# A change to a kernel

A Trainium2 kernel in raw Bass. Each change is traced through the code before it is run; then its result is given, and at the end why.

## The inputs

From the reference program:

~~~python
kernel_name = 'mk_conv_preact_d4_conv_nchw128_r2_f963cf'
~~~

The reference program's inputs, by name, type and shape:

~~~text
x: float32 [16, 64, 64, 64]
L0_conv_experts: float32 [4, 64, 64, 3, 3]
L0_conv_bias: float32 [4, 64]
L0_conv_w1: float32 [32, 64]
L0_conv_b1: float32 [32]
L0_conv_w2: float32 [4, 32]
L0_conv_b2: float32 [4]
L1_conv_w_d: float32 [64, 64, 9]
L1_conv_b_d: float32 [64]
L1_conv_w_u: float32 [64, 64, 9]
L1_conv_b_u: float32 [64]
L1_conv_w_r: float32 [64, 64, 9]
L1_conv_b_r: float32 [64]
L1_conv_w_l: float32 [64, 64, 9]
L1_conv_b_l: float32 [64]
L2_conv_qk_w: float32 [128, 64]
L2_conv_qk_b: float32 [128]
L2_conv_lepe_w: float32 [64, 1, 3, 3]
L2_conv_lepe_b: float32 [64]
L3_conv_w_d: float32 [64, 64, 9]
L3_conv_b_d: float32 [64]
L3_conv_w_u: float32 [64, 64, 9]
L3_conv_b_u: float32 [64]
L3_conv_w_r: float32 [64, 64, 9]
L3_conv_b_r: float32 [64]
L3_conv_w_l: float32 [64, 64, 9]
L3_conv_b_l: float32 [64]
~~~

## The kernel

This version passes the check below. Parts that the changes do not touch are left out, as marked.

~~~python
from contextlib import ExitStack
import concourse.bass as bass
from concourse import mybir
P = 128
B, C, H, W = 16, 64, 64, 64
HALF = 64
J = 32
GROUPS = 32
KTAPS = 9
NBLK = 5
NB = B // 2
PADJ = 2
STEPS = 63
# ... lines 14 to 19 left out
def semaphores(nc, ctx, tag):
    taken = []
    def sem(name):
        taken.append(nc.alloc_semaphore(name=f"{tag}_{name}"))
        return taken[-1]
    def clear():
        nc.clear_and_free_semaphores(taken)
# ... lines 27 to 48 stand in the diff
    pads_ready = sem("pads_ready")
    row_b_ready = [sem(f"row_b_ready{p}") for p in range(2)]
    conv_done = [sem(f"conv_done{p}") for p in range(2)]
# ... lines 52 to 172 stand in the diff
CH = 4
CB = J // CH
WP = W + 2
KE = 4
HID = 32
# ... lines 178 to 182 left out
class Chain:
    def __init__(self, eng, sem):
        self.eng, self.sem, self.count, self.offset = eng, sem, 0, 0
    def step(self, instruction):
        instruction.then_inc(self.sem, 1)
        self.count += 1
        self.eng.wait_ge(self.sem, self.offset + self.count)
    def carry(self, pause):
        self.eng.tensor_tensor(pause, pause, pause, ALU.mult).then_inc(self.sem, 1)
# ... lines 192 to 205 left out
def newton_rsqrt(eng, chain, out, guess, half_var, one_half, tmp, ready):
    for i in range(3):
        chain.step(eng.tensor_tensor(tmp, guess, guess, ALU.mult))
        chain.step(eng.tensor_tensor(tmp, tmp, half_var, ALU.mult))
        chain.step(eng.tensor_tensor(tmp, one_half, tmp, ALU.subtract))
        if i < 2:
            chain.step(eng.tensor_tensor(guess, guess, tmp, ALU.mult))
    eng.tensor_tensor(out, guess, tmp, ALU.mult).then_inc(ready, 1)
def rsqrt_guess(nc, chain, guess, half, var):
    chain.step(nc.vector.tensor_scalar(half.bitcast(I32), var.bitcast(I32), 1, None, ALU.logical_shift_right))
    chain.step(nc.vector.tensor_scalar(var, var, 0.5, None, ALU.mult))
    return nc.vector.tensor_scalar(guess.bitcast(I32), half.bitcast(I32), -1.0, float(0x5f3759df), ALU.mult, ALU.add)
def dyn_conv(nc, ctx, S, x_in, x1_out, experts, bias_k, w1, b1, w2, b2, group_avg):
    def sb(name, shape, dt=F32):
# ... lines 220 to 226 stand in the diff
    w_mix = sb("w_mix", [P, 2 * 3, P])
    w_hi = sb("w_hi", [P, 2 * 3, P], F32R)
    w_lo = sb("w_lo", [P, 2 * 3, P], F32R)
    avg = sb("avg", [P, P])
    ones = sb("ones", [HID, P])
    w1s = sb("w1s", [P, HID])
    zeros = sb("zeros", [P, W])
# ... lines 234 to 246 left out
    conv = [ctx.enter_context(nc.psum_tensor(f"dc_conv{u}", [P, 512], F32)) for u in range(2)]
# ... lines 248 to 253 left out
    xn_ready, hi_ready, lo_ready = sem("xn_ready"), sem("hi_ready"), sem("lo_ready")
    conv_done, evac_done, w_ready = sem("conv_done"), sem("evac_done"), sem("w_ready")
# ... lines 256 to 258 left out
    logit_done, logit_ready, prob_ready = sem("logit_done"), sem("logit_ready"), sem("prob_ready")
    dve_step, pool_step = sem("dve_step"), sem("pool_step")
    RES, INP, BOTH = slice(0, 1), slice(1, 2), slice(0, 2)
    def chunk(t, q):
# ... lines 263 to 269 stand in the diff
        return INP if isinstance(n, int) and n == 0 else RES if isinstance(n, int) and n == B - 1 else BOTH
    def walk(eng, sample, chain=None, per_turn=0):
        sample(0, 0)
        sample(0, 1)
        with eng.Fori(0, TURNS) as t:
# ... lines 275 to 282 left out
    with nc.Block() as block:
        @block.sync
        def _(sp):
            def load(n, u):
                for half in range(2):
                    sp.dma_start(raw[u][half * HALF:(half + 1) * HALF, :, :],
                                 x_in[bass.ds(n, 1), :, :, half, :].rearrange("a c i w -> (a c) i w")
                                 ).then_inc(raw_in[u], 16)
            def store(n, u):
                sp.wait_ge(evac_done, n * CH + CH)
                sp.dma_start(x1_out[bass.ds(n, 1), :, :].rearrange("a p f -> (a p) f"),
                             raw[u][:, :, :].rearrange("p i w -> p (i w)")).then_inc(x1_stored, 16)
            for n in range(PER):
                load(n, n)
            with sp.Fori(0, B // PER - 1) as t:
                for u in range(PER):
                    n = t * PER + u
                    store(n, u)
                    sp.wait_ge(x1_stored, n * 16 + 16)
                    sp.wait_ge(s_done, n * 4 + 4)
                    load(n + PER, u)
            for n in range(B - PER, B):
                store(n, n % PER)
            sp.wait_ge(x1_stored, 16 * B)
        @block.gpsimd
        def _(pool):
            pool.dma_start(avg[:, :], group_avg).then_inc(consts_in, 16)
            for half in range(2):
                pool.dma_start(w1s[half * HALF:(half + 1) * HALF, :], w1).then_inc(consts_in, 16)
                pool.dma_start(bks[half * HALF:(half + 1) * HALF, :], bias_k).then_inc(consts_in, 16)
            pool.dma_start(b1s, b1.rearrange("(c a) -> c a", a=1)).then_inc(consts_in, 16)
            pool.dma_start(w2s, w2).then_inc(consts_in, 16)
            pool.dma_start(b2s, b2.rearrange("(a k) -> a k", a=1).to_broadcast([P, KE])).then_inc(consts_in, 16)
            chain = Chain(pool, pool_step)
            def rstd(r, parity, c):
                pool.wait_ge(var_ready, r + 1)
                newton_rsqrt(nc.gpsimd, chain, affine[parity][:, 0, c], guess[:, c], var[:, c], three_halves[:, c], sq_pool[:, c], rstd_ready)
# ... lines 320 to 326 stand in the diff
                low(n, 0)
                low(n, 1)
                rstd(n + 1, k % 2, cols(n))
                low(n, 2)
                low(n, 3)
            pool.wait_ge(set_up, 7)
            rstd(0, 1, INP)
            walk(pool, sample, chain, PER * NEWTON_STEPS)
            rstd(B + 1, 0, RES)
        @block.scalar
        def _(act):
            act.wait_ge(ex_zeroed, 1)
            for m, pi, po, kh in ((0, 0, 0, 1), (0, 0, 1, 0), (0, 1, 0, 2), (0, 1, 1, 1), (1, 0, 1, 2), (1, 1, 0, 0)):
                for k in range(KE):
                    act.dma_start(ex[pi * HALF:(pi + 1) * HALF, k, 3 * m:3 * m + 3, po * C:(po + 1) * C],
                                   experts[:, k, kh, :, :]).then_inc(ex_in, 16)
            def normalise(t, k, q):
                n, u, x = t * PER + k, q % 2, raw[k % PER]
                scale, shift = affine[(k + 1) % 2][:, 0, INP], affine[(k + 1) % 2][:, 1, INP]
                ev, od = slice(0, HALF), slice(HALF, P)
                act.wait_ge(affine_ready, n + 1)
                wait_from(act, lo_ready, n * CH + (q - 1))
# ... lines 349 to 360 stand in the diff
                nc.scalar.activation(h, hid_ps, ACT.Relu, bias=b1s, scale=0.5).then_inc(h_ready, 1)
            def exps(m):
                act.wait_ge(logit_ready, m + 1)
                nc.scalar.activation(prob, logit, ACT.Exp, accum_out=total).then_inc(prob_ready, 1)
            def to_slot(n, u, parity, round_):
                act.wait_ge(affine_ready, round_ + 1)
                for pw in range(2):
                    dst, src, scale, shift = slot_move(n, u, parity, 1, pw)
                    nc.scalar.activation(dst, src, ACT.Identity, bias=shift, scale=scale).then_inc(s_done, 1)
            def sample(t, k):
                n = t * PER + k
                first, last = isinstance(n, int) and n == 0, isinstance(n, int) and n == B - 1
# ... lines 373 to 390 left out
        def _(pe):
# ... lines 392 to 400 left out
            def products_high(n, q, m):
                g, u = n * CH + q, q % 2
                if m == 0:
                    pe.wait_ge(hi_ready, g + 1)
                    wait_from(pe, evac_done, g - 1)
                    if q == 0:
                        pe.wait_ge(w_ready, n + 1)
# ... lines 408 to 411 left out
            def products_low(n, q):
                g, u = n * CH + q, q % 2
                pe.wait_ge(lo_ready, g + 1)
# ... lines 415 to 418 left out
                mm.then_inc(conv_done, 1)
# ... lines 420 to 447 left out
        def _(dve):
# ... lines 449 to 458 left out
            def squares(c):
                chain.step(nc.vector.tensor_tensor(sq[:, c], mv[:, c, 0], mv[:, c, 0], ALU.mult))
                nc.vector.tensor_copy(me[:, c, 0], mv[:, c, 0])
                nc.vector.tensor_tensor(me[:, c, 1], sq[:, c], mv[:, c, 1], ALU.add).then_inc(me_ready, 1)
# ... lines 463 to 469 left out
            def group_affine(r, parity, c):
                dve.wait_ge(rstd_ready, r + 1)
                nc.vector.scalar_tensor_tensor(out=affine[parity][:, 1, c], in0=gs[:, c, 0], scalar=-1.0,
                                               in1=affine[parity][:, 0, c], op0=ALU.mult,
                                               op1=ALU.mult).then_inc(affine_ready, 1)
                dve.wait_ge(affine_ready, r + 1)
            def gate_mean(parity):
                nc.vector.tensor_scalar(gmean, mv[:, INP, 0], affine[parity][:, 0, INP], affine[parity][:, 1, INP],
                                        ALU.mult, ALU.add).then_inc(gmean_ready, 1)
            def to_slot(n, u, parity):
                for pw in range(2):
                    dst, src, scale, shift = slot_move(n, u, parity, 0, pw)
                    nc.vector.tensor_scalar(dst, src, scale, shift, ALU.mult, ALU.add).then_inc(s_done, 1)
            def gate_hidden(m):
                dve.wait_ge(h_ready, m + 1)
                nc.vector.tensor_scalar(w2h, w2s, h, None, ALU.mult).then_inc(w2h_ready, 1)
            def softmax_in(m):
# ... lines 487 to 489 left out
                nc.vector.tensor_scalar(logit, logit, top, None, ALU.subtract).then_inc(logit_ready, 1)
# ... lines 491 to 494 left out
            def mix(m, k):
                if k == 0:
                    added = nc.vector.tensor_scalar(w_mix[:, :, :], ex[:, 0, :, :], alpha[:, 0:1], None, ALU.mult)
                else:
                    chain.wait_for(marks["mix"])
                    added = nc.vector.scalar_tensor_tensor(out=w_mix[:, :, :], in0=ex[:, k, :, :], scalar=alpha[:, k:k + 1],
                                                           in1=w_mix[:, :, :], op0=ALU.mult, op1=ALU.add)
                marks["mix"] = chain.mark(added)
            def split_weights(m):
                wait_from(dve, conv_done, m * CH)
                chain.wait_for(marks["mix"])
                chain.step(nc.vector.tensor_copy(w_hi[:, :, :], w_mix[:, :, :]))
                nc.vector.tensor_tensor(w_lo[:, :, :], w_mix[:, :, :], w_hi[:, :, :].bitcast(F32),
                                        ALU.subtract).then_inc(w_ready, 1)
            def split_chunk(n, q):
# ... lines 510 to 516 stand in the diff
                nc.vector.scalar_tensor_tensor(out=x, in0=conv[q % 2][:, :], scalar=beff, in1=x,
                                               op0=ALU.add, op1=ALU.add).then_inc(evac_done, 1)
                dve.wait_ge(evac_done, g + 1)
                marks["result"] = chain.mark(nc.vector.bn_stats(bn[:, 0, q, :], x))
            def effective_bias():
                chain.step(nc.vector.tensor_tensor(bprod, bks, alpha, ALU.mult))
                chain.step(nc.vector.reduce_sum(beff, bprod, AX_X))
            def sample(t, k):
                n = t * PER + k
                first, last = isinstance(n, int) and n == 0, isinstance(n, int) and n == B - 1
# ... lines 527 to 599 left out
def attention(nc, ctx, S, x1, x2, x3, consts, cos_k, sin_k, cos_q, sin_q, wqk, bqk, lepe_w, lepe_b):
    def sb(name, shape, dt=F32):
        return ctx.enter_context(nc.sbuf_tensor(f"at_{name}", shape, dt))
    sem = semaphores(nc, ctx, "at")
# ... lines 604 to 669 left out
    def table(which, b):
        return tab_k[:, which, b * 8:(b + 1) * 8, :].unsqueeze(3).to_broadcast([P, 8, J, 2])
# ... lines 672 to 676 left out
        return res[:, :, c * QR:(c + 1) * QR].rearrange("p c h -> p h c")
    def tap_views(t, c, out):
        kh, kw = t
        c0, c1 = (1 if kh == 0 else 0), (C - 1 if kh == 2 else C)
# ... lines 681 to 687 stand in the diff
    last = lambda m: isinstance(m, int) and m == B - 1
    with nc.Block() as block:
        @block.sync
        def _(sp):
            def load_x1(m):
                sp.dma_start(xr[:, :, :].rearrange("p i w -> p (i w)"),
                             x1[bass.ds(m * -1 + (B - 1), 1), :, :].rearrange("a p f -> (a p) f")).then_inc(x1_in, 16)
            def halves(ap, m):
                return [ap[bass.ds(m * -1 + (B - 1), 1)].rearrange("a c h w -> (a c) h w")[:, :, g * J:(g + 1) * J] for g in range(2)]
            def store_x2(m):
                sp.wait_ge(x2_ready, m + 1)
                for half in range(2):
                    sp.dma_start(x2[bass.ds(m * -1 + (B - 1), 1)].rearrange("a c (i q) w -> (a c) q i w", q=2)[:, half],
                                 xr[half * HALF:(half + 1) * HALF, :, :]).then_inc(x2_stored, 16)
            load_x1(0)
            store_x2(0)
            def sample(m):
                before, after = m * 32, m + 1
                if not isinstance(m, int):
                    m = sp.snap(m)
                    before, after = sp.snap(m * 32), sp.snap(m + 1)
                if not last(m):
                    sp.wait_ge(g_ready, after)
                sp.wait_ge(x2_stored, before + 32)
                if not last(m):
                    load_x1(m + 1)
                if not first(m):
                    for q in range(2):
                        sp.wait_ge(x3_stored[q], before)
                    sp.wait_ge(s_done, before)
                for g, src in enumerate(halves(x2, m)):
                    sp.dma_start(res[g * HALF:(g + 1) * HALF, :, :], src).then_inc(res_in, 16)
                if not last(m):
                    store_x2(m + 1)
                sp.wait_ge(out_added, m * 4 + 4)
                for g in range(2):
                    for q in range(2):
                        dst = x3[bass.ds(m * -1 + (B - 1), 1), q * HALF:(q + 1) * HALF, :].rearrange(
                            "a p (i w) -> (a p) i w", i=J)[:, :, g * J:(g + 1) * J]
                        src = res[g * HALF:(g + 1) * HALF, :, :].rearrange("p (i q) w -> p q i w", q=2)[:, q]
                        sp.dma_start(dst, src).then_inc(x3_stored[q], 16)
            walk(sp, sample)
            for q in range(2):
                sp.wait_ge(x3_stored[q], 32 * B)
        @block.gpsimd
        def _(pool):
# ... lines 734 to 740 left out
            for g in range(2):
                part = slice(g * HALF, (g + 1) * HALF)
                pool.dma_start(wq[part, part], wqk[:, 0:W]).then_inc(consts_in, 16)
                pool.dma_start(wk[part, part], wqk[:, W:2 * W]).then_inc(consts_in, 16)
                pool.dma_start(bq[part, :], bqk[0:W].rearrange("(c a) -> c a", a=1)).then_inc(consts_in, 16)
                pool.dma_start(lw[part, :], lepe_w).then_inc(consts_in, 16)
                pool.dma_start(lb[part, :], lepe_b.rearrange("(c a) -> c a", a=1)).then_inc(consts_in, 16)
            pool.dma_start(bk[:, :], bqk[W:2 * W].rearrange("(a k) -> a k", a=1).to_broadcast([P, W])).then_inc(consts_in, 16)
# ... lines 749 to 752 left out
            def to_result(m, c):
# ... lines 754 to 756 left out
                nc.gpsimd.tensor_tensor(res_rows(c), res_rows(c), lepe[c % 2], ALU.add).then_inc(out_added, 1)
# ... lines 758 to 794 left out
        def _(act):
# ... lines 796 to 845 left out
            def to_slot(m):
                act.wait_ge(affine_ready[RES], m + 1)
                for pw in range(2):
                    dst, src, scale, shift = slot_move(m, 1, pw)
# ... lines 850 to 882 left out
        def _(pe):
# ... lines 884 to 936 left out
            def turn_chunk(m, b):
# ... lines 938 to 941 left out
                for i in range(4):
                    row = b * 8 + i * 2
                    mm = nc.tensor.transpose(tk_ps[b % 2][:, i * P:(i + 1) * P], G[:, row:row + 2, :], ident)
                mm.then_inc(tr_done, 1)
            def k_chunk(m, b):
# ... lines 947 to 949 left out
                for i in range(4):
                    row = b * 8 + i * 2
# ... lines 952 to 1018 left out
        def _(dve):
# ... lines 1020 to 1024 left out
            def stats(kind):
# ... lines 1026 to 1031 left out
                nc.vector.tensor_tensor(me[:, c, 1], sq[:, c], mv[:, c, 1], ALU.add).then_inc(me_ready[kind], 1)
            def group_var(kind, r):
# ... lines 1034 to 1036 left out
                chain.step(nc.vector.tensor_tensor(sq[:, c], gs[:, c, 0], gs[:, c, 0], ALU.mult))
                chain.step(nc.vector.scalar_tensor_tensor(out=var[:, c], in0=gs[:, c, 1], scalar=GN_EPS, in1=sq[:, c],
                                                          op0=ALU.add, op1=ALU.subtract))
                rsqrt_guess(nc, chain, guess[:, c], sq[:, c], var[:, c]).then_inc(var_ready[kind], 1)
            def group_affine(kind, r):
                c = slice(kind, kind + 1)
                dve.wait_ge(rstd_ready[kind], r + 1)
                nc.vector.scalar_tensor_tensor(out=affine[:, 1, c], in0=gs[:, c, 0], scalar=-1.0,
                                               in1=affine[:, 0, c], op0=ALU.mult, op1=ALU.mult).then_inc(affine_ready[kind], 1)
# ... lines 1046 to 1052 stand in the diff
                    dve.wait_ge(x2_ready, m + 1)
                part_stats(INP, xr[:, q * 8:(q + 1) * 8, :].rearrange("p i w -> p (i w)"), q)
            def result_stats(m, q):
                if q == 0:
                    dve.wait_ge(out_added, m * 4 + 4)
                part_stats(RES, res[:, q * 16:(q + 1) * 16, :].rearrange("p i w -> p (i w)"), q)
            def to_slot(m):
                group_affine(RES, m)
                dve.wait_ge(affine_ready[RES], m + 1)
                for pw in range(2):
                    dst, src, scale, shift = slot_move(m, 0, pw)
                    nc.vector.tensor_scalar(dst, src, scale, shift, ALU.mult, ALU.add).then_inc(s_done, 8)
            def k_bias(m, b):
# ... lines 1066 to 1068 left out
                nc.vector.tensor_tensor(kt[b % 2][:, :, :], tk_ps[b % 2][:, :].rearrange("p (i j) -> p i j", i=8),
                                        bk[:, :].unsqueeze(1).to_broadcast([P, 8, W]), ALU.add).then_inc(kt_ready, 1)
            def k_elu(m, b):
# ... lines 1072 to 1074 left out
                nc.vector.scalar_tensor_tensor(out=k[:, :, :], in0=ke[b % 2][:, :, :], scalar=1.0, in1=k[:, :, :],
                                               op0=ALU.min, op1=ALU.add).then_inc(kk_ready, 1)
            def k_cos(m, b):
# ... lines 1078 to 1085 left out
                nc.vector.tensor_tensor(pairs(kcs[b % 2][:, :, 0, :]), pairs(k[:, :, :]), table(0, b), ALU.mult).then_inc(kc_ready, 1)
            def q_elu(m, c):
# ... lines 1088 to 1090 left out
                nc.vector.scalar_tensor_tensor(out=q[:, :, :], in0=q[:, :, :], scalar=1.0, in1=qr[c % 2][:, :, :],
                                               op0=ALU.min, op1=ALU.add).then_inc(qq_ready, 1)
# ... lines 1093 to 1098 left out
            def q_scale(m, c):
# ... lines 1100 to 1102 left out
                nc.vector.tensor_tensor(q[:, :, :], q[:, :, :], bank_rows(zb_ps), ALU.mult).then_inc(qz_ready, 1)
            def q_cos(m, c):
                g = m * 4 + c
                dve.wait_ge(qz_ready, g + 1)
                nc.vector.tensor_tensor(qr[c % 2][:, :, :], qe[c % 2][:, :, :], angle(0, c), ALU.mult).then_inc(qc_ready, 1)
            def tap(m, c, i):
# ... lines 1109 to 1115 left out
                done = nc.vector.scalar_tensor_tensor(out=out, in0=x, scalar=w, in1=out, op0=ALU.mult, op1=ALU.add)
                if i < len(DVE_TAPS) - 1:
                    marks["tap"] = chain.mark(done)
                else:
                    done.then_inc(taps_done, 1)
            def lepe_sum(m, c):
# ... lines 1122 to 1124 left out
                nc.vector.tensor_tensor(lepe[c % 2], lepe[c % 2], bank_rows(out_ps[c % 2]), ALU.add).then_inc(lepe_ready, 1)
            def weights(m):
                dve.wait_ge(rot_done, m + 1)
                chain.step(nc.vector.tensor_copy(ks, ks_ps))
                nc.vector.tensor_scalar(km[:, :], mask[:, 0:P:HD], ks, None, ALU.mult).then_inc(km_ready, 1)
# ... lines 1130 to 1225 left out
            for i, t in enumerate(PE_TAPS):
                w = lw[:, 3 * t[0] + t[1]:3 * t[0] + t[1] + 1]
                nc.vector.tensor_scalar(diag[:, i, :], ident, w, None, ALU.mult).then_inc(set_up, 1)
# ... lines 1229 to 1240 left out
def attention_constants():
# ... lines 1242 to 1248 left out
    for d in range(W):
        for out in (d, d + HALF):
            even = d % 2 == 0
# ... lines 1252 to 1267 left out
BUFS = 4
def x3_loads(nc, x3, x3_buf, loaded):
    with nc.Block() as block:
        @block.sync
        def _(sp):
            for n in range(BUFS):
                sp.dma_start(x3_buf[n][:, :, :].rearrange("p i w -> p (i w)"), x3[n]).then_inc(loaded[n], 16)
def final_sum(nc, ctx, S, x3, out, x3_buf, loaded):
    out_buf = [ctx.enter_context(nc.sbuf_tensor(f"fs_out{u}", [P, J, W], F32)) for u in range(BUFS)]
    sem = semaphores(nc, ctx, "fs")
# ... lines 1278 to 1281 left out
    def walk(eng, sample):
        for u in range(BUFS):
            sample(u, 0, u)
        with eng.Fori(0, B // BUFS - 1) as t:
            for u in range(BUFS):
                sample(t * BUFS + (u + BUFS), t + 1, u)
    def part_sum(which, eng, n, u, half, parity):
        rows = slice(half * 16, half * 16 + 16)
# ... lines 1290 to 1296 stand in the diff
        def _(sp):
            with sp.Fori(0, B // BUFS - 1) as t:
                for u in range(BUFS):
                    n = t * BUFS + u
                    summed = sp.snap(n * COUNT + COUNT)
                    sp.wait_ge(added[0], summed)
                    sp.wait_ge(added[1], summed)
                    sp.dma_start(x3_buf[u][:, :, :].rearrange("p i w -> p (i w)"),
                                 x3[bass.ds(n + BUFS, 1)].rearrange("a p f -> (a p) f")).then_inc(loaded[u], 16)
        @block.scalar
        def _(act):
            with act.Fori(0, B // BUFS) as t:
                for u in range(BUFS):
                    n = t * BUFS + u
                    summed = act.snap(n * COUNT + COUNT)
                    act.wait_ge(added[0], summed)
                    act.wait_ge(added[1], summed)
                    for half in range(2):
                        act.dma_start(out[bass.ds(n, 1), :, half * J:(half + 1) * J, :].rearrange("a c h w -> (a c) (h w)"),
                                      out_buf[u][half * HALF:(half + 1) * HALF, :, :].rearrange("p h w -> p (h w)")
                                      ).then_inc(stored[u], 16)
            for u in range(BUFS):
                act.wait_ge(stored[u], 32 * (B // BUFS))
        @block.vector
        def _(dve):
            def sample(n, t, u):
                dve.wait_ge(loaded[u], t * 16 + 16)
                wait_from(dve, stored[u], t * 32)
                for half, parity in PARTS[0]:
                    part_sum(0, nc.vector, n, u, half, parity)
            walk(dve, sample)
        @block.gpsimd
        def _(pool):
            def sample(n, t, u):
                pool.wait_ge(loaded[u], t * 16 + 16)
                wait_from(pool, stored[u], t * 32)
                for half, parity in PARTS[1]:
                    part_sum(1, nc.gpsimd, n, u, half, parity)
            walk(pool, sample)
def build(nc, a, out):
    x1 = nc.dram_tensor("x1_scratch", [B, P, J * W], F32, kind="Internal").ap()
# ... lines 1338 to 1356 stand in the diff
                      a["L2_conv_qk_w"], a["L2_conv_qk_b"], a["L2_conv_lepe_w"], a["L2_conv_lepe_b"])
        x3_buf = [whole.enter_context(nc.sbuf_tensor(f"x3_buf{u}", [P, J, W], F32)) for u in range(BUFS)]
        loaded = [nc.alloc_semaphore(name=f"x3_loaded{u}") for u in range(BUFS)]
        x3_loads(nc, x3, x3_buf, loaded)
        scnn(3)
        with ExitStack() as ctx:
            final_sum(nc, ctx, S, x3, out, x3_buf, loaded)
# ... lines 1364 to 1370 left out
    for layer in (1, 3):
# ... lines 1372 to 1387 left out
~~~

## The check

Each version is built for the chip and then run in the instruction-level simulator with its race detector on. The run must end, and the outputs must be finite and agree with the reference within bounds. A version can fail by a data race, a semaphore race, a deadlock, NaN or inf, wrong values, a read of memory that it has not written, or a refusal by the build. The simulator fills memory that was never written with NaN and refuses most reads of bytes that still belong to an earlier tile.

## Change 1, to the kernel above

~~~diff
--- before.py
+++ after.py
@@ -27,22 +27,49 @@
         nc.all_engine_barrier()
     ctx.callback(clear)
     return sem
-def sweep_pair(nc, ctx, S, base, w_taps, biases, tag):
+BLOCKS = J + 1
+BLOCK = 2 * J * B
+def row_view(S, row, p):
+    return S[:, bass.ds(row, 1), :, p * NB:(p + 1) * NB].rearrange("p a j b -> p (a j) b")
+def column_view(S, w, p):
+    return S[:, 2:2 * BLOCKS, :, :].rearrange("p (a q) j b -> p a (q j) b", q=2)[:, :, bass.ds(w, 1), p * NB:(p + 1) * NB].rearrange(
+        "p a w b -> p a (w b)")
+def columns_of(S, n):
+    return S[:, 2:2 * BLOCKS, :, :].rearrange("p (a q) j b -> p a (q j) b", q=2)[:, :, :, bass.ds(n, 1)].rearrange("p a w b -> p a (w b)")
+class SweepWeights:
+    def __init__(self, nc, ctx, tag):
+        sb = lambda name, shape, dt=F32: ctx.enter_context(nc.sbuf_tensor(f"{tag}_{name}", shape, dt))
+        self.raw = sb("w_raw", [P, 4, NBLK * P])
+        self.bias = sb("bias", [P, 4])
+        self.neg_bias = sb("neg_bias", [P, 4])
+        sem = semaphores(nc, ctx, f"{tag}w")
+        self.zeroed = sem("zeroed")
+        self.loaded = [sem(f"loaded{k}") for k in range(4)]
+def load_sweep_weights(sp, weights, w_taps, biases):
+    for k in range(4):
+        blocks = weights.raw[:, k, :].rearrange("p (s o c) -> p s o c", s=NBLK, o=2)
+        for pi in range(2):
+            for po in range(2):
+                s0 = 1 if pi < po else 0
+                s1 = NBLK - 1 if pi > po else NBLK
+                t0 = 2 * s0 + pi - po
+                sp.dma_start(blocks[pi * HALF:(pi + 1) * HALF, s0:s1, po, :],
+                             w_taps[k][:, t0:t0 + 2 * (s1 - s0) - 1:2, :]).then_inc(weights.loaded[k], 16)
+        for half in range(2):
+            sp.dma_start(weights.bias[half * HALF:(half + 1) * HALF, k:k + 1],
+                         biases[k].rearrange("(c a) -> c a", a=1)).then_inc(weights.loaded[k], 16)
+LOADS = 6 * 16
+def sweeps(nc, ctx, S, weights, tag, fetch):
     def sb(name, shape, dt=F32):
         return ctx.enter_context(nc.sbuf_tensor(f"{tag}_{name}", shape, dt))
     sem = semaphores(nc, ctx, tag)
-    w_raw = sb("w_raw", [P, 2, NBLK * P])
-    w_hi = sb("w_hi", [P, 2, NBLK * P], F32R)
-    w_lo = sb("w_lo", [P, 2, NBLK * P], F32R)
-    bias = sb("bias", [P, 2])
-    neg_bias = sb("neg_bias", [P, 2])
+    w_raw, bias, neg_bias, loaded = weights.raw, weights.bias, weights.neg_bias, weights.loaded
+    w_hi = sb("w_hi", [P, 4, NBLK * P], F32R)
+    w_lo = sb("w_lo", [P, 4, NBLK * P], F32R)
     row_b = [sb(f"row_b{p}", [P, J, NB]) for p in range(2)]
     x_hi = [sb(f"x_hi{p}", [P, J + 2 * PADJ, NB], F32R) for p in range(2)]
     x_lo = [sb(f"x_lo{p}", [P, J + 2 * PADJ, NB], F32R) for p in range(2)]
     conv = [ctx.enter_context(nc.psum_tensor(f"{tag}_conv{p}", [P, 512], F32)) for p in range(2)]
-    w_zeroed = sem("w_zeroed")
-    w_loaded = sem("w_loaded")
-    b_loaded = sem("b_loaded")
     b_ready = sem("b_ready")
     w_hi_ready = sem("w_hi_ready")
     w_ready = sem("w_ready")
@@ -52,121 +79,134 @@
     new_ready = [sem(f"new_ready{p}") for p in range(2)]
     hi_ready = [sem(f"hi_ready{p}") for p in range(2)]
     lo_ready = [sem(f"lo_ready{p}") for p in range(2)]
-    def slots(p):
-        return slice(base + p * NB, base + (p + 1) * NB)
+    act_moved, dve_moved = sem("act_moved"), sem("dve_moved")
     def inner(tile):
         return tile[:, PADJ:PADJ + J, :]
-    def row_of(p, row):
-        return S[:, slots(p), row, :].rearrange("p b j -> p j b") if isinstance(row, int) else S[:, slots(p), row, :].rearrange("p b a j -> p (a j) b")
-    def sums(p):
-        return conv[p][:, 0:NB * J].rearrange("p (j b) -> p j b", b=NB)
-    def biased(p):
-        return row_b[p][:, :, :]
+    def line(k, at, p):
+        return row_view(S, at, p) if k < 2 else column_view(S, at, p)
+    def at_step(k, i):
+        return i + 1 if k % 2 == 0 else i * -1 + (STEPS - 1)
+    def done_before(k, i):
+        return i + k * STEPS
+    def turns_before(k, i):
+        return i + (k * STEPS + k // 2)
+    def quarter(hj, pw, ph):
+        src = S[pw * HALF:(pw + 1) * HALF, bass.ds(hj * 2 + ph, 1), :, :].rearrange("p a j b -> p (a j) b")
+        dst = S[ph * HALF:(ph + 1) * HALF, bass.ds(hj * 2 + 2, 2), :, :].rearrange("p q (j r) b -> p (q j) r b", r=2)[:, :, pw, :]
+        return dst, src
+    QUARTERS = [(0, 0), (1, 0), (0, 1), (1, 1)]
     with nc.Block() as block:
         @block.sync
         def _(sp):
-            sp.wait_ge(w_zeroed, 1)
-            for k in range(2):
-                blocks = w_raw[:, k, :].rearrange("p (s o c) -> p s o c", s=NBLK, o=2)
-                for pi in range(2):
-                    for po in range(2):
-                        s0 = 1 if pi < po else 0
-                        s1 = NBLK - 1 if pi > po else NBLK
-                        t0 = 2 * s0 + pi - po
-                        sp.dma_start(blocks[pi * HALF:(pi + 1) * HALF, s0:s1, po, :],
-                                     w_taps[k][:, t0:t0 + 2 * (s1 - s0) - 1:2, :]).then_inc(w_loaded, 16)
+            sp.wait_ge(weights.zeroed, 1)
+            fetch(sp)
+        @block.scalar
+        def _(act):
+            def biased_row(k, i, p):
+                act.wait_ge(hi_ready[p], turns_before(k, i) + 1)
+                nc.scalar.activation(row_b[p][:, :, :], line(k, at_step(k, i), p), ACT.Identity,
+                                     bias=bias[:, k:k + 1]).then_inc(row_b_ready[p], 1)
+            def move(hj, q):
+                nc.scalar.copy(*quarter(hj, *QUARTERS[q])).then_inc(act_moved, 1)
+            act.wait_ge(loaded[0], LOADS)
+            for p in range(2):
+                biased_row(0, 0, p)
+            for k in range(1, 4):
+                act.wait_ge(loaded[k], LOADS)
+                nc.scalar.copy(w_hi[:, k, :], w_raw[:, k, :]).then_inc(w_hi_ready, 1)
+            with act.Fori(0, STEPS - 1) as i:
+                for p in range(2):
+                    biased_row(0, act.snap(i + 1), p)
+            for p in range(2):
+                biased_row(1, 0, p)
+            with act.Fori(0, J - 1) as t:
+                hj = act.snap(t * -1 + (J - 1))
+                odd, even = act.snap(t * 2 + 1), act.snap(t * 2 + 2)
+                biased_row(1, odd, 0)
+                biased_row(1, odd, 1)
+                for p in range(2):
+                    act.wait_ge(new_ready[p], odd + STEPS)
+                move(hj, 0)
+                biased_row(1, even, 0)
+                move(hj, 1)
+                biased_row(1, even, 1)
+                move(hj, 2)
+                move(hj, 3)
+            for p in range(2):
+                act.wait_ge(new_ready[p], 2 * STEPS)
+            move(0, 0)
+            move(0, 1)
+            for k in range(2, 4):
+                with act.Fori(0, STEPS) as i:
+                    for p in range(2):
+                        biased_row(k, act.snap(i), p)
         @block.gpsimd
         def _(pool):
-            for k in range(2):
-                for half in range(2):
-                    pool.dma_start(bias[half * HALF:(half + 1) * HALF, k:k + 1],
-                                   biases[k].rearrange("(c a) -> c a", a=1)).then_inc(b_loaded, 16)
-        @block.scalar
-        def _(act):
-            act.wait_ge(b_loaded, 64)
-            for k in range(2):
-                with act.Fori(0, STEPS) as i:
-                    row = act.snap(i + 1 if k == 0 else i * -1 + (STEPS - 1))
-                    step = act.snap(i + (k * STEPS + 1))
-                    for p in range(2):
-                        act.wait_ge(hi_ready[p], step)
-                        nc.scalar.activation(biased(p), row_of(p, bass.ds(row, 1)),
-                                             ACT.Identity, bias=bias[:, k:k + 1]).then_inc(row_b_ready[p], 1)
+            for k in range(1, 4):
+                pool.wait_ge(w_hi_ready, k)
+                nc.gpsimd.tensor_tensor(w_lo[:, k, :], w_raw[:, k, :], w_hi[:, k, :].bitcast(F32), ALU.subtract).then_inc(w_ready, 1)
         @block.vector
         def _(dve):
-            nc.vector.memset(w_raw[:, :, :], 0.0).then_inc(w_zeroed, 1)
+            def split(p, row, turns):
+                nc.vector.tensor_scalar(inner(x_hi[p]), row, 1.0, None, ALU.mult).then_inc(hi_ready[p], 1)
+                dve.wait_ge(hi_ready[p], turns)
+                nc.vector.tensor_tensor(inner(x_lo[p]), row, inner(x_hi[p]).bitcast(F32), ALU.subtract).then_inc(lo_ready[p], 1)
+            def step(k, i, p):
+                done = done_before(k, i)
+                row = line(k, at_step(k, i), p)
+                dve.wait_ge(row_b_ready[p], done + 1)
+                dve.wait_ge(conv_done[p], done + 1)
+                nc.vector.scalar_tensor_tensor(
+                    out=row, in0=conv[p][:, 0:NB * J].rearrange("p (j b) -> p j b", b=NB),
+                    scalar=neg_bias[:, k:k + 1], in1=row_b[p][:, :, :],
+                    op0=ALU.max, op1=ALU.add).then_inc(new_ready[p], 1)
+                dve.wait_ge(new_ready[p], done + 1)
+                split(p, row, turns_before(k, i) + 2)
+            nc.vector.memset(w_raw[:, :, :], 0.0).then_inc(weights.zeroed, 1)
             for p in range(2):
                 nc.vector.memset(x_hi[p][:, :, :].bitcast(F32), 0.0).then_inc(pads_ready, 1)
                 nc.vector.memset(x_lo[p][:, :, :].bitcast(F32), 0.0).then_inc(pads_ready, 1)
-            dve.wait_ge(b_loaded, 64)
-            nc.vector.tensor_scalar_mul(neg_bias[:, :], bias[:, :], -1.0).then_inc(b_ready, 1)
             dve.wait_ge(pads_ready, 4)
             for p in range(2):
-                nc.vector.tensor_copy(inner(x_hi[p]), row_of(p, 0)).then_inc(hi_ready[p], 1)
-                dve.wait_ge(hi_ready[p], 1)
-                nc.vector.tensor_tensor(inner(x_lo[p]), row_of(p, 0), inner(x_hi[p]).bitcast(F32), ALU.subtract).then_inc(lo_ready[p], 1)
-            dve.wait_ge(w_loaded, 8 * 16)
-            nc.vector.tensor_copy(w_hi[:, :, :], w_raw[:, :, :]).then_inc(w_hi_ready, 1)
-            dve.wait_ge(w_hi_ready, 1)
-            nc.vector.tensor_tensor(w_lo[:, :, :], w_raw[:, :, :], w_hi[:, :, :].bitcast(F32),
-                                    ALU.subtract).then_inc(w_ready, 1)
+                split(p, line(0, 0, p), 1)
+            dve.wait_ge(loaded[0], LOADS)
+            nc.vector.tensor_copy(w_hi[:, 0, :], w_raw[:, 0, :]).then_inc(b_ready, 1)
             dve.wait_ge(b_ready, 1)
-            for k in range(2):
+            nc.vector.tensor_tensor(w_lo[:, 0, :], w_raw[:, 0, :], w_hi[:, 0, :].bitcast(F32), ALU.subtract).then_inc(w_ready, 1)
+            for k in range(1, 4):
+                dve.wait_ge(loaded[k], LOADS)
+            nc.vector.tensor_scalar_mul(neg_bias[:, :], bias[:, :], -1.0).then_inc(b_ready, 1)
+            dve.wait_ge(b_ready, 2)
+            for k in range(4):
+                if k == 2:
+                    for q in range(2, 4):
+                        nc.vector.tensor_copy(*quarter(0, *QUARTERS[q])).then_inc(dve_moved, 1)
+                    dve.wait_ge(act_moved, 4 * (J - 1) + 2)
+                    dve.wait_ge(dve_moved, 2)
+                    for p in range(2):
+                        dve.wait_ge(conv_done[p], 2 * STEPS)
+                        split(p, line(2, 0, p), 2 * STEPS + 2)
                 with dve.Fori(0, STEPS) as i:
-                    row = dve.snap(i + 1 if k == 0 else i * -1 + (STEPS - 1))
-                    step = dve.snap(i + (k * STEPS + 1))
                     for p in range(2):
-                        new = row_of(p, bass.ds(row, 1))
-                        dve.wait_ge(row_b_ready[p], step)
-                        dve.wait_ge(conv_done[p], step)
-                        nc.vector.scalar_tensor_tensor(
-                            out=new, in0=sums(p), scalar=neg_bias[:, k:k + 1], in1=biased(p),
-                            op0=ALU.max, op1=ALU.add).then_inc(new_ready[p], 1)
-                        dve.wait_ge(new_ready[p], step)
-                        nc.vector.tensor_scalar(inner(x_hi[p]), new, 1.0, None, ALU.mult).then_inc(hi_ready[p], 1)
-                        dve.wait_ge(hi_ready[p], step + 1)
-                        nc.vector.tensor_tensor(inner(x_lo[p]), new, inner(x_hi[p]).bitcast(F32), ALU.subtract).then_inc(lo_ready[p], 1)
+                        step(k, dve.snap(i), p)
         @block.tensor
         def _(pe):
-            pe.wait_ge(w_ready, 1)
-            for k in range(2):
+            for k in range(4):
+                pe.wait_ge(w_ready, 1 if k == 0 else 4)
                 with pe.Fori(0, STEPS) as i:
-                    step = pe.snap(i + (k * STEPS + 1))
+                    turns = pe.snap(turns_before(k, i) + 1)
                     for p in range(2):
                         out = conv[p][:, 0:NB * J]
-                        pe.wait_ge(hi_ready[p], step)
+                        pe.wait_ge(hi_ready[p], turns)
                         for s in range(NBLK):
                             for n, w in enumerate((w_hi, w_lo)):
                                 nc.tensor.matmul(out, w[:, k, s * P:(s + 1) * P], x_hi[p][:, s:s + J, :],
                                                  start=(s == 0 and n == 0), stop=False)
-                        pe.wait_ge(lo_ready[p], step)
+                        pe.wait_ge(lo_ready[p], turns)
                         for s in range(NBLK):
                             mm = nc.tensor.matmul(out, w_hi[:, k, s * P:(s + 1) * P], x_lo[p][:, s:s + J, :],
                                                   start=False, stop=(s == NBLK - 1))
                         mm.then_inc(conv_done[p], 1)
-def relayout(nc, ctx, S, tag):
-    MOVES = [[(0, 0, 0, J), (1, 0, 0, J), (0, 1, 0, J // 2)], [(0, 1, J // 2, J), (1, 1, 0, J)]]
-    sem = semaphores(nc, ctx, tag)
-    moved = [sem(f"moved_{e}") for e in ("dve", "act")]
-    def quarter(b, pw, ph, h0, h1):
-        src = S[pw * HALF:(pw + 1) * HALF, bass.ds(b + 1, 1), :, :].rearrange("p a (h q) w -> p (a q) h w", q=2)[:, ph, h0:h1]
-        dst = S[ph * HALF:(ph + 1) * HALF, bass.ds(b, 1), :, :].rearrange("p a (w q) h -> p (a q) h w", q=2)[:, pw, h0:h1]
-        return dst, src
-    with nc.Block() as block:
-        @block.vector
-        def _(dve):
-            with dve.Fori(0, B) as b:
-                for move in MOVES[0]:
-                    nc.vector.tensor_copy(*quarter(b, *move)).then_inc(moved[0], 1)
-                for m, moves in zip(moved, MOVES):
-                    dve.wait_ge(m, b * len(moves) + len(moves))
-        @block.scalar
-        def _(act):
-            with act.Fori(0, B) as b:
-                for move in MOVES[1]:
-                    nc.scalar.copy(*quarter(b, *move)).then_inc(moved[1], 1)
-                for m, moves in zip(moved, MOVES):
-                    act.wait_ge(m, b * len(moves) + len(moves))
 def wait_from(eng, sem, value):
     if not isinstance(value, int) or value > 0:
         eng.wait_ge(sem, value)
@@ -220,7 +260,7 @@
         return ctx.enter_context(nc.sbuf_tensor(f"dc_{name}", shape, dt))
     sem = semaphores(nc, ctx, "dc")
     raw = [sb(f"raw{u}", [P, J, W]) for u in range(PER)]
-    xn = S[:, 0, :, :].rearrange("p a b -> p (a b)").rearrange("p (u m i w) -> p u m i w", u=2, m=2, i=CB)
+    xn = [S[:, 2 * J:2 * BLOCKS, :, :].rearrange("p q j b -> p (q j b)").rearrange("p (m i w) -> p m i w", m=2, i=CB), sb("xn1", [P, 2, CB, W])[:, :, :, :]]
     xz_hi = [sb(f"xz_hi{u}", [P, 2, CB, WP], F32R) for u in range(2)]
     xz_lo = [sb(f"xz_lo{u}", [P, 2, CB, WP], F32R) for u in range(2)]
     ex = sb("ex", [P, KE, 2 * 3, P])
@@ -263,7 +303,7 @@
         return t[:, q * CB:(q + 1) * CB, :].rearrange("p i w -> p (i w)")
     def slot_move(n, u, parity, ph, pw):
         part = slice(ph * HALF, (ph + 1) * HALF)
-        dst = S[pw * HALF:(pw + 1) * HALF, bass.ds(n + 1, 1), :, :].rearrange("p a (h q) w -> p (a q) h w", q=2)[:, ph]
+        dst = S[pw * HALF:(pw + 1) * HALF, ph:2 * J:2, :, bass.ds(n, 1)].rearrange("p h w a -> p h (w a)")
         src = raw[u][part, :, :].rearrange("p i (w q) -> p q i w", q=2)[:, pw]
         return dst, src, affine[parity][part, 0, RES], affine[parity][part, 1, RES]
     def cols(n):
@@ -320,7 +360,7 @@
             def low(n, q):
                 u = q % 2
                 pool.wait_ge(hi_ready, n * CH + (q + 1))
-                nc.gpsimd.tensor_tensor(xz_lo[u][:, :, :, 1:W + 1], xn[:, u, :, :, :],
+                nc.gpsimd.tensor_tensor(xz_lo[u][:, :, :, 1:W + 1], xn[u],
                                         xz_hi[u][:, :, :, 1:W + 1].bitcast(F32), ALU.subtract).then_inc(lo_ready, 1)
             def sample(t, k):
                 n = t * PER + k
@@ -349,12 +389,12 @@
                 parts = [(slice(0, P), 0, 0, q * CB, CB), (ev, 1, 0, q * CB + 1, CB), (od, 1, 0, q * CB - 1, CB)]
                 if q == 0:
                     parts[2] = (od, 1, 1, 0, CB - 1)
-                    nc.scalar.activation(xn[od, u, 1, 0, :], zeros[od, :], ACT.Identity).then_inc(xn_ready, 1)
+                    nc.scalar.activation(xn[u][od, 1, 0, :], zeros[od, :], ACT.Identity).then_inc(xn_ready, 1)
                 if q == CH - 1:
                     parts[1] = (ev, 1, 0, q * CB + 1, CB - 1)
-                    nc.scalar.activation(xn[ev, u, 1, CB - 1, :], zeros[ev, :], ACT.Identity).then_inc(xn_ready, 1)
+                    nc.scalar.activation(xn[u][ev, 1, CB - 1, :], zeros[ev, :], ACT.Identity).then_inc(xn_ready, 1)
                 for part, m, to, at, rows in parts:
-                    nc.scalar.activation(xn[part, u, m, to:to + rows, :], x[part, at:at + rows, :], ACT.Identity,
+                    nc.scalar.activation(xn[u][part, m, to:to + rows, :], x[part, at:at + rows, :], ACT.Identity,
                                          bias=shift[part, :], scale=scale[part, :]).then_inc(xn_ready, 1)
             def hidden(m):
                 act.wait_ge(hid_done, m + 1)
@@ -510,7 +550,7 @@
                 g, u = n * CH + q, q % 2
                 dve.wait_ge(xn_ready, n * NORM_OPS[-1] + NORM_OPS[q])
                 wait_from(dve, conv_done, g - 1)
-                nc.vector.tensor_copy(xz_hi[u][:, :, :, 1:W + 1], xn[:, u, :, :, :]).then_inc(hi_ready, 1)
+                nc.vector.tensor_copy(xz_hi[u][:, :, :, 1:W + 1], xn[u]).then_inc(hi_ready, 1)
             def residual(g, u_raw, q):
                 dve.wait_ge(conv_done, g + 1)
                 x = chunk(raw[u_raw], q)
@@ -681,7 +721,7 @@
         return out[:, :, c0:c1], T[:, kw + c * QR:kw + (c + 1) * QR, c0 + kh - 1:c1 + kh - 1]
     def slot_move(m, g, pw):
         part = slice(g * HALF, (g + 1) * HALF)
-        dst = S[pw * HALF:(pw + 1) * HALF, bass.ds(m * -1 + B, 1), :, g * 16:(g + 1) * 16].rearrange("p a h w -> p (a h) w")
+        dst = S[pw * HALF:(pw + 1) * HALF, 0:2 * J, g * 16:(g + 1) * 16, bass.ds(m * -1 + (B - 1), 1)].rearrange("p h w a -> p h (w a)")
         src = res[part, :, :].rearrange("p c (w q) -> p q c w", q=2)[:, pw]
         return dst, src, affine[part, 0, RES:RES + 1], affine[part, 1, RES:RES + 1]
     first = lambda m: isinstance(m, int) and m == 0
@@ -1046,7 +1086,7 @@
             def add_x1(m):
                 dve.wait_ge(x1_in, m * 16 + 16)
                 nc.vector.tensor_tensor(xr[:, :, :], xr[:, :, :],
-                                        S[:, bass.ds(m * -1 + (B - 1), 1), :, :].rearrange("p a w i -> p i (a w)"),
+                                        columns_of(S, m * -1 + (B - 1)),
                                         ALU.add).then_inc(x2_ready, 1)
             def input_stats(m, q):
                 if q == 0:
@@ -1290,7 +1330,7 @@
         src, dst = slice(parity * HALF, (parity + 1) * HALF), slice(half * HALF, (half + 1) * HALF)
         eng.tensor_tensor(out_buf[u][dst, :, :].rearrange("p (i q) w -> p q i w", q=2)[:, parity],
                           x3_buf[u][src, rows, :],
-                          S[src, bass.ds(n, 1), :, rows].rearrange("p a w i -> p i (a w)"),
+                          columns_of(S, n)[src, rows, :],
                           ALU.add).then_inc(added[which], COUNT // len(PARTS[which]))
     with nc.Block() as block:
         @block.sync
@@ -1338,19 +1378,17 @@
     x2 = nc.dram_tensor("x2_scratch", [B, C, H, W], F32, kind="Internal").ap()
     x3 = nc.dram_tensor("x3_scratch", [B, P, J * W], F32, kind="Internal").ap()
     with ExitStack() as whole:
-        S = whole.enter_context(nc.sbuf_tensor("S", [P, B + 1, H, J], F32))
-        def scnn(layer):
-            for first, second, base in (("d", "u", 1), ("r", "l", 0)):
-                with ExitStack() as ctx:
-                    names = [f"L{layer}_conv_{{}}_{k}" for k in (first, second)]
-                    sweep_pair(nc, ctx, S, base, [a[n.format("w")] for n in names], [a[n.format("b")] for n in names],
-                               f"L{layer}{first}{second}")
-                if base:
-                    with ExitStack() as ctx:
-                        relayout(nc, ctx, S, f"L{layer}re")
+        S = whole.enter_context(nc.sbuf_tensor("S", [P, 2 * BLOCKS, J, B], F32))
         with ExitStack() as ctx:
             dyn_conv(nc, ctx, S, a["x"], x1, a["L0_conv_experts"], a["L0_conv_bias"], a["L0_conv_w1"], a["L0_conv_b1"],
                      a["L0_conv_w2"], a["L0_conv_b2"], a["group_avg"])
+        def fetch(layer, weights):
+            names = [f"L{layer}_conv_{{}}_{k}" for k in "durl"]
+            return lambda sp: load_sweep_weights(sp, weights, [a[n.format("w")] for n in names], [a[n.format("b")] for n in names])
+        def scnn(layer):
+            with ExitStack() as ctx:
+                weights = SweepWeights(nc, ctx, f"L{layer}")
+                sweeps(nc, ctx, S, weights, f"L{layer}", fetch(layer, weights))
         scnn(1)
         with ExitStack() as ctx:
             attention(nc, ctx, S, x1, x2, x3, a["matrices"], a["cos_k"], a["sin_k"], a["cos_q"], a["sin_q"],
~~~

### Trace

1. Hunks in order.
   - Sweeps: `sweep_pair` and `relayout` are replaced by view helpers on the new S, `SweepWeights`, `load_sweep_weights` and `sweeps`. These cover four directions, the semaphores `zeroed`, `loaded[k]`, `act_moved`, `dve_moved`, `w_ready`, `w_hi_ready`, and weights of 4×640.
   - dyn_conv: `xn` becomes a list, one half in S rows 64 and 65 and the other in `xn1`. `slot_move`, `low`, `normalise` and `split_chunk` follow it.
   - attention: `slot_move` and `add_x1` use the new layout.
   - final sum: `part_sum` reads through `columns_of`.
   - build: S becomes `[P, 66, 32, 16]`, and `scnn` makes one call.

2. Space. S was 17·64·32·4 = 139264 bytes per partition and is now 66·32·16·4 = 135168, which is 4096 less. `xn1` adds 2·8·64·4 = 4096 in dyn_conv, so that phase is level. A sweep holds S, three weight tensors of 10240 each, row_b 2048, x_hi 2304 and x_lo 2304, about 172.6 KB, and the layer 3 sweep holds the four `x3_buf` of 8192 each as well, about 205.3 KB. That is under the usable space that the Trainium skill's "SBUF — State Buffer" gives.

3. dyn_conv. `S[:, 64:66]` flattens to 1024 elements, and m·i·w = 2·8·64 = 1024. `slot_move` writes `ph:2 * J:2`, rows 0..63 only, so it never meets xn[0]. Its destination is [64, 32, 32], against a source of i=32, w=32. The shapes agree.

4. Layout of the four sweeps. Rows hold h, j holds w//2 and the partition half holds w%2. In `column_view`, a is h//2 and (q j) is w over rows 2..65. `quarter` reads row 2hj+ph of half pw and writes half ph, rows 2hj+2 and 2hj+3, at w = 2j+pw. Source and destination are both 64×32×16. `columns_of` gives p, a = 32, w = 64, which matches `xr` and `x3_buf` rows. Attention's destination, rows 0..63 with j in g·16..g·16+15, puts h at row h and w//2 at j. `res` is 64 rows by 32, which agrees.

5. Counts. `turns_before`(0,0)+1 = 1, met by the first split. (0,62)+2 = 64 = `turns_before`(1,0)+1. (1,62)+2 = 127. The extra split waits for 2·63+2 = 128 = `turns_before`(2,0)+1, so the extra turn is counted. (3,0)+1 = 63·3+1+1 = 191, and (2,62)+2 = 62+127+2 = 191. `conv_done` at k=2 is 126 before x_hi is overwritten. `LOADS` = 96, from four weight blocks and two bias halves for each k. No deadlock appears here: `act_moved` reaches 31·4+2 = 126, the value waited for.

6. Start of a sweep: who can raise `w_ready`? DVE does so through `w_lo[:, 0, :]` `.then_inc(w_ready, 1)`, after `loaded[0]`. Pool does so three times, for k=1..3, each after `pool.wait_ge(w_hi_ready, k)`. PE first waits `pe.wait_ge(w_ready, 1 if k == 0 else 4)`, so for 1. Is Pool's first increment held behind DVE's? `w_hi_ready` comes from ACT: `act.wait_ge(loaded[0], LOADS)`, two `biased_row(0, 0, p)` calls that wait only `hi_ready[p]` ≥ 1, then `loaded[1]`, then the copy. `hi_ready` reaches 1 in the split, which DVE issues before it even waits for `loaded[0]`. Nothing in the chain split → ACT copy → Pool subtract passes through DVE's `w_lo[:, 0, :]`.

7. So PE's wait for 1 can be met by DVE's increment or by Pool's k=1 increment. In the second case PE would read `w_lo[:, 0, :]` before DVE has written it. PE's other waits, `hi_ready` 1 and `lo_ready` 1, come from the splits, and the latter stands after the first ten matmuls. Neither covers w_lo. On likely timing DVE wins, since ACT first does two rows, waits for another load, copies 640 elements, and Pool then subtracts. That is timing and no order. The wait for 4 at k=1..3 is the full count and is sound.

8. Are the other counters single-source or waited in full? `b_ready` is DVE only. `w_hi_ready` is ACT only, in program order. `row_b_ready` is ACT only. `pads_ready` is waited in full at 4. `act_moved` and `dve_moved` have one engine each. Each `loaded[k]` is waited only at its total of 96. `w_ready` is the one shared counter with a partial wait.

9. Moves during the up sweep. Trip t=0: hj=31, sources are rows 62 and 63, the wait is `new_ready` ≥ 64 (up step 0 wrote row 62), and destinations are rows 64, 65. Middle trip t=15: hj=16, sources 32 and 33, the wait is 94, and up step 30 wrote row 32. Destinations 34, 35 were last split for up step 28, and that split feeds conv 29, whose `conv_done` precedes `new_ready` 94. Reads and writes are ordered there. Trip t=30: hj=1, sources 2 and 3, destinations 4, 5, with `odd`=61 and `even`=62.

10. End of the up sweep. ACT issues `biased_row(1, even, 1)`, then `move(hj, 2)`, then `move(hj, 3)`. The last is pw=1, ph=1, reading S[64:128, row 3]. DVE ends step(1, 62, 1) after `row_b_ready[1]` ≥ 126, which stands before those two moves. It then issues `nc.vector.tensor_copy(*quarter(0, *QUARTERS[q]))` for q=2,3, writing S[64:128, rows 2..3]. Does a wait cover ACT's read of row 3? `dve.wait_ge(act_moved, ...)` stands after the copies, and `conv_done` and `hi_ready` carry nothing from those moves. The Trainium skill's architecture page says engines run in parallel and synchronize only through semaphores, so this is a second fault: a write unordered with a read.

11. ACT's own reuse: move(hj-1) writes rows that move(hj) read. Between them ACT's later row activation raises `row_b_ready`, DVE answers with `new_ready`, and ACT waits for it. ACT is strict FIFO by the skill's TensorE page, so this closes.

12. Weighing. Two faults stand. The shared `w_ready` is met at PE's first wait in the layer 1 sweep: two unordered engines can satisfy the value 1, whatever the timing picks. The race on row 3 comes 126 steps later, at the turn to columns. Layout, counts and space hold. The forecast is a semaphore race reported first, with a data race as the next most likely label.

Verdict before the run: it fails with a semaphore race (chance of passing: 7 in 100).

### Result

The version failed with a semaphore race.

~~~text
SemaphoreRace: Pool (I-3218) increments semaphore 107:L1_w_ready from 1 to 2 and is not ordered after PE (I-3424)'s wait for it >= 1, which can be met by DVE (I-3240) (incremented it to 1) and also by this update: on hardware the wait may pass after either.
~~~

## Trying a fix

Steps 6 and 7 found it: PE (I-3424) waits for L1_w_ready >= 1, meant for DVE (I-3240), yet Pool (I-3218) can raise it too. Pool must increment after DVE. Step 10's unordered write of row 3 is mended too, by a wait for 124 moves before DVE's copies.

~~~diff
--- before.py
+++ after.py
@@ -143,4 +143,5 @@
         @block.gpsimd
         def _(pool):
+            pool.wait_ge(w_ready, 1)
             for k in range(1, 4):
                 pool.wait_ge(w_hi_ready, k)
@@ -180,4 +181,5 @@
             for k in range(4):
                 if k == 2:
+                    dve.wait_ge(act_moved, 4 * (J - 1))
                     for q in range(2, 4):
                         nc.vector.tensor_copy(*quarter(0, *QUARTERS[q])).then_inc(dve_moved, 1)
~~~

Pool's three increments now follow DVE's, the only one that can meet a wait for 1; DVE's needs nothing from Pool, so no cycle arises. ACT reaches act_moved 124 before move(0, 0) and needs only new_ready 126, which DVE has issued by then. The totals stay 4 and 126, and no space is added. The remaining risk is another fault in dyn_conv, attention or the column sweeps, hidden until now by the first stop. Chance of passing: 77 in 100.

The patched version failed with a data race.

~~~text
RaceCondition: Single-core race (core 0)
WRITE(S) without proper synchronization with prior op READ(S) which is Activation instruction #450, but this WRITE is only synchronized with Activation instructions through #449.
Prior Instruction I-3121 : ACT TensorCopy out=[dt.float32@S_set:R[Activation_tmp_3134][[33792, 64], [32, 32], [1, 16]]] in=[dt.float32@S_set:R[Activation_tmp_3128][[33792, 64], [1, 512]]]  update:S[L1_act_moved]++1
Current Instruction I-3063 : ACT TensorCopy out=[dt.float32@S_set:R[Activation_tmp_3082][[33792, 64], [32, 32], [1, 16]]] in=[dt.float32@S_set:R[Activation_tmp_3074][[33792, 64], [1, 512]]]  update:S[L1_act_moved]++1
~~~

### A second try, on top of the first

The semaphore race is gone; a fault that it hid now shows. ACT's copy I-3063 writes S while ACT's copy I-3121, #450, may still read it; the writer is synchronized only through #449. By the bodies, #450 is likely move(hj, 2), which reads half 0 of row 2hj+1, and I-3063 the next trip's move(hj, 0), which writes half 0 of rows 2hj+2 and 2hj+3, with hj one lower. Its wait, new_ready >= odd + 63, counts step odd - 1. That step needs only the row_b_ready of the earlier trip's biased_row(1, even, p), issued before that move(hj, 2). So step 11 credited the wait with one row too many. move(hj, 0) needs a wait that follows a later row; biased_row(1, even, 0) holds one. After the loop move(0, 0) has the same slip against row 3, and no later row; it needs act_moved >= 124.

~~~diff
--- before.py
+++ after.py
@@ -127,6 +127,6 @@
                 for p in range(2):
                     act.wait_ge(new_ready[p], odd + STEPS)
+                biased_row(1, even, 0)
                 move(hj, 0)
-                biased_row(1, even, 0)
                 move(hj, 1)
                 biased_row(1, even, 1)
@@ -135,4 +135,5 @@
             for p in range(2):
                 act.wait_ge(new_ready[p], 2 * STEPS)
+            act.wait_ge(act_moved, 4 * (J - 1))
             move(0, 0)
             move(0, 1)
~~~

biased_row(1, even, 0) waits for hi_ready[0] >= even + 64, the split after step odd. That step needs row_b_ready[0] from biased_row(1, odd, 0), issued after all four earlier moves, so every move of a trip is covered. The new wait for 124 is met by the loop's own moves, and no total changes. No cycle is added, since that row needs no move. A hidden fault in the column sweeps or a later phase remains the main risk. Chance of passing: 80 in 100.

The patched version passed the check.

The patched version passed, in the simulator and not on a chip. The second run bears out the cure of the semaphore race; no run tested alone DVE's wait for 124 or the last two edits. Each fault is cured. Given up: Pool's first subtraction beside DVE's `w_lo[:, 0, :]`, and `move(hj, 0)` beside step `odd` of `p` = 0. The first try's "needs only new_ready 126" is false: the loop's last wait on `new_ready` is for 124, and `hi_ready[0]` and `hi_ready[1]` must reach 126.

## Why change 1 failed

For a wait for at least a count, an increment that it does not count is safe when ordered after the wait, or after the increments that it counts. The message shows the ambiguity; Pool's increment had neither order. Before the change, DVE alone raised `w_ready`, once.

The second run showed another rule: a write over rows that an earlier copy on the same engine reads needs a semaphore path from that copy or an explicit drain, and issue order alone did not satisfy the race detector. The path must start at that copy or at a later compute instruction of that engine. The `new_ready` wait began at an earlier row. The removed `relayout` waited for all the moves of one b before the next.

A chip could be harmed by the first fault too. By the rule quoted in step 10, only a semaphore orders two engines, so if Pool came first PE could read `w_lo[:, 0, :]` before it was written. How often timing would allow that was not run. Whether the race between ACT's own copies would harm a chip was not run either.

The trace in hindsight. The forecast was right, by the right cause. Steps 6 and 7 decided it.

Step 11 is false: "DVE answers with `new_ready`, and ACT waits for it". ACT waits for one step less, the answer to the row before `move(hj, 2)`. So step 9's "Reads and writes are ordered there" is false as well: at t=15 `move(16, 0)` writes row 35, which `move(17, 2)` reads. After the loop the same gap stands between `move(1, 2)`, which reads S[0:64, row 3], and `move(0, 0)`. Step 12's "Two faults stand" therefore counts too few.

Step 10's fault holds by the code. The patched version removes it with DVE's added wait for `act_moved` ≥ 124 before its copies. No message named it, so it was not run to a report.

To carry over. When a rewrite lets a second engine increment a semaphore, check every wait below the full count for an increment of the other engine that is ordered neither after the wait nor after the increments it counts. Where a wait is to cover an engine's own earlier read, count which instruction it answers, in the loop and at its exit.
